# Fp32 Winograd matmul with gated LoRA experts and per-sequence adapter matmuls

A Trainium2 kernel in Tile, and a series of changes to it. Each change is traced through the code, then its result is given.

The kernel multiplies 2048 tokens by a 1024 × 1024 weight with the Winograd form of Strassen's scheme, one call of opening or product per block product, each of which applies the scheme a second time and, for some of its own products, a third time in what is called a leaf. TensorE accumulates into three two-bank pairs and two single banks of PSUM. VectorE forms most of the operand sums and evicts together with ScalarE, and DMAs with accumulate form some sums of x blocks and join block results. Top-two gates scale the LoRA activations hT, which are transposed into hg and used as extra matmul operands, and a last loop applies one adapter matrix per sequence. Much of the VectorE work is held in a Python list called queue: ahead emits what a modelled clock says is ready, force emits what a matmul needs, and the order of emission is the order in which dependences between instructions are recorded.

## The inputs

The reference program's inputs, by name, type and shape:

~~~text
x: float32 [8, 256, 1024]
itok_B_0_7: int32 [8]
itok_B_0_15: int32 [8]
L0_cond_W: float32 [1024, 1024]
L0_cond_Wr: float32 [8, 1024]
L0_cond_A: float32 [8, 16, 1024]
L0_cond_B: float32 [8, 1024, 16]
L1_cond_weight: float32 [16, 1024, 1024]
~~~

## The kernel

This version passes the check below.

~~~python
from contextlib import ExitStack
import concourse.bass as bass
import concourse.tile as tile
from concourse import mybir
from concourse.bass import ts
from concourse.masks import make_identity
from concourse._compat import with_exitstack
F32 = mybir.dt.float32
I32 = mybir.dt.int32
AF = mybir.ActivationFunctionType
ALU = mybir.AluOpType
AX = mybir.AxisListType
PSUM = bass.MemoryType.PSUM
P = 128
NE = 8
LANG_BIAS = 5.0
SCALING = 2.0
NEG = -3.0e38
WARM = 6
@with_exitstack
def kernel_body(
    ctx: ExitStack,
    tc: tile.TileContext,
    xT: bass.AP,
    lang: bass.AP,
    adapt: bass.AP,
    w11T: bass.AP,
    wT: bass.AP,
    awT: bass.AP,
    bT: bass.AP,
    w1: bass.AP,
    out: bass.AP,
):
    nc = tc.nc
    D = O = 1024
    E = NE
    ER = awT.shape[2] - E
    EA = ER + E
    R = ER // E
    NB = lang.shape[1]
    NAD = w1.shape[0]
    S = 256
    KC = D // P
    KH = KC // 2
    TH = NB * S // 2
    TQ = TH // 2
    OG = O // 2
    OQ = OG // 2
    C = TH // P
    CQ = C // 2
    SH = S // 2
    const = ctx.enter_context(tc.tile_pool(name="const", bufs=1))
    blocks = ctx.enter_context(tc.tile_pool(name="blocks", bufs=1))
    sub1 = ctx.enter_context(tc.tile_pool(name="sub1", bufs=1))
    sub2 = ctx.enter_context(tc.tile_pool(name="sub2", bufs=2))
    sub3 = ctx.enter_context(tc.tile_pool(name="sub3", bufs=1))
    psum = ctx.enter_context(tc.tile_pool(name="psum", bufs=1, space=PSUM))
    IJ = ("11", "12", "21", "22")
    xb = {ij: blocks.tile([P, KH, TH], F32, name=f"x{ij}") for ij in IJ}
    yb = {ij: blocks.tile([P, KH, TH], F32, name=f"y{ij}") for ij in IJ}
    wb = {ij: blocks.tile([P, KH, OG], F32, name=f"w{ij}") for ij in IJ}
    def flat(blk):
        return blk.rearrange("p k n -> p (k n)")
    def pair(name, n):
        return psum.tile([P, 2, TQ], F32, name=name, tag=f"pair{n}")
    def single(name, n):
        return psum.tile([P, TQ], F32, name=name, tag=f"single{n}")
    def halves(pair_):
        return [pair_[:, v, :] for v in range(2)]
    def singles(name):
        return [single(f"{name}{v}", v) for v in range(2)]
    role = [0, 1, 2]
    def roles(name):
        a, x, b = role
        role[:] = [x, b, a]
        return lambda which: pair(f"{which}_{name}", dict(A=a, X=x, B=b)[which])
    def yq(ij):
        return flat(yb[ij]).rearrange("p (q m n) -> p q m n", q=4, m=2)
    def xk(k, j, c):
        return xb[f"{k // KH + 1}{j+1}"][:, k % KH, c * TQ : (c + 1) * TQ]
    aw_sb = flat(yb["12"])[:, : KC * EA].rearrange("p (k e) -> p k e", k=KC)
    hT = [flat(yb["22"])[:, j * C * ER : (j + 1) * C * ER].rearrange("p (c e) -> p c e", c=C) for j in range(2)]
    small = {}
    def rtile(shape, tag):
        if tag not in small:
            n = 1
            for s in shape[1:]:
                n *= s
            at = small.get(None, KC * EA)
            small[None] = at + n
            t = flat(yb["12"])[:, at : at + n]
            small[tag] = t if len(shape) == 2 else t.rearrange("p (c e) -> p c e", c=shape[1])
        return small[tag]
    b_sb = const.tile([ER, O], F32, name="b_sb")
    ids = const.tile([1, 2, NB], I32, name="ids")
    def load_x(queue, i, j, c, k0, k1):
        queue.dma_start(
            xb[f"{i+1}{j+1}"][:, k0:k1, c * TQ : (c + 1) * TQ], xT[i, j, c, k0:k1].rearrange("k p n -> p k n")
        )
    def load_w(i, j):
        nc.sync.dma_start(wb[f"{i+1}{j+1}"], wT[2 * i + j - 1])
    def load_w11(queue, h, k0, k1):
        queue.dma_start(
            wb["11"][:, k0:k1, h * OQ : (h + 1) * OQ], w11T[h, k0:k1].rearrange("k p n -> p k n")
        )
    def load_aw(queue, k0, k1):
        queue.dma_start(aw_sb[:, k0:k1, :], awT[k0:k1].rearrange("k p e -> p k e"))
    load_w11(nc.scalar, 0, 2, 3)
    load_x(nc.sync, 0, 0, 0, 2, 3)
    load_aw(nc.scalar, 2, 4)
    load_x(nc.sync, 0, 0, 0, 3, 4)
    load_w11(nc.scalar, 0, 3, 4)
    load_x(nc.sync, 0, 0, 0, 0, 1)
    load_w11(nc.scalar, 0, 0, 2)
    load_x(nc.sync, 0, 0, 0, 1, 2)
    load_aw(nc.scalar, 0, 2)
    load_w11(nc.sync, 1, 0, 4)
    load_x(nc.sync, 0, 0, 1, 0, 2)
    load_x(nc.sync, 0, 0, 1, 2, 4)
    load_aw(nc.sync, 4, 8)
    load_x(nc.sync, 1, 0, 0, 0, 4)
    load_x(nc.sync, 1, 0, 1, 0, 4)
    load_x(nc.sync, 0, 1, 0, 0, 4)
    load_x(nc.sync, 1, 1, 0, 0, 4)
    load_x(nc.sync, 0, 1, 1, 0, 4)
    load_x(nc.sync, 1, 1, 1, 0, 4)
    load_w(0, 1)
    nc.sync.dma_start(b_sb, bT)
    load_w(1, 1)
    load_w(1, 0)
    ident = const.tile([P, P], F32, name="ident")
    make_identity(nc, ident)
    desc_i = const.tile([P, E], I32, name="desc_i")
    nc.gpsimd.iota(desc_i, pattern=[[-1, E]], base=E, channel_multiplier=0)
    ecol_i = const.tile([P, E], I32, name="ecol_i")
    nc.gpsimd.iota(ecol_i, pattern=[[1, E]], base=0, channel_multiplier=0)
    desc = const.tile([P, E], F32, name="desc")
    nc.vector.tensor_copy(desc, desc_i)
    ecol = const.tile([P, E], F32, name="ecol")
    nc.vector.tensor_copy(ecol, ecol_i)
    nc.gpsimd.dma_start(ids[:, 0, :], lang)
    nc.gpsimd.dma_start(ids[:, 1, :], adapt)
    ids_f = const.tile([1, 2 * NB], F32, name="ids_f")
    bias = const.tile([P, NB, E], F32, name="bias")
    aid_i = const.tile([1, NB], I32, name="aid_i")
    ones = const.tile([1, P], F32, name="ones")
    nc.vector.memset(ones, 1.0)
    def use_ids(wide):
        nc.vector.tensor_tensor(
            bias,
            wide.unsqueeze(2).to_broadcast([P, NB, E]),
            ecol.unsqueeze(1).to_broadcast([P, NB, E]),
            ALU.is_equal,
        )
        nc.vector.tensor_scalar(bias, bias, LANG_BIAS, None, ALU.mult)
    def use_adapter_ids():
        nc.vector.tensor_copy(ids_f, ids.rearrange("o t b -> o (t b)"))
        wrap = const.tile([1, NB], F32, name="wrap")
        nc.vector.tensor_scalar(wrap, ids_f[:, NB:], 0.0, float(NAD), ALU.is_lt, ALU.mult)
        nc.vector.tensor_tensor(wrap, ids_f[:, NB:], wrap, ALU.add)
        nc.vector.tensor_scalar(aid_i, wrap, 0.0, float(NAD - 1), ALU.max, ALU.min)
    def copy(out_, x, scale=1.0):
        if scale == 1.0:
            nc.scalar.copy(out_, x)
        else:
            nc.scalar.activation(out_, x, AF.Copy, scale=scale)
    def tt(out_, x, y, op):
        nc.vector.tensor_tensor(out_, x, y, op)
    def add(out_, x, y):
        tt(out_, x, y, ALU.add)
    def minus(out_, x, y):
        tt(out_, x, y, ALU.subtract)
    def add_identity(blk, k0=0, k1=KH):
        d = bass.AP(blk.tensor, blk.offset + k0 * (OG + P), [blk.ap[0], [OG + P, k1 - k0], [1, P]])
        add(d, d, ident.unsqueeze(1).to_broadcast([P, k1 - k0, P]))
    hg = [const.tile([ER, 2, TQ], F32, name=f"hg{j}") for j in range(2)]
    lg = [rtile([P, C, E], f"lg{j}") for j in range(2)]
    gate8 = {}
    projected = {}
    def project(j, c, banks=None, some=range(KC), first=True, last=True):
        if first:
            projected[j, c] = banks
        ps = projected[j, c]
        for k in some:
            for r in range(CQ):
                v, u = divmod(r, 2)
                nc.tensor.matmul(
                    ps[v][:, u * EA : (u + 1) * EA],
                    lhsT=xk(k, j, c)[:, ts(r, P)],
                    rhs=aw_sb[:, k, :],
                    start=(first and k == some[0] and u == 0),
                    stop=(last and k == some[-1]),
                    skip_group_check=True,
                )
    def take(j, c):
        ps = projected[j, c]
        b0 = (2 * j + c) * (CQ // 2)
        for v in range(2):
            two = slice(c * CQ + 2 * v, c * CQ + 2 * v + 2)
            h = ps[v][:, : 2 * EA].rearrange("p (u e) -> p u e", u=2)
            add(lg[j][:, two, :], h[:, :, ER:], bias[:, b0 + v, :].unsqueeze(1).to_broadcast([P, 2, E]))
            nc.scalar.copy(hT[j][:, two, :], h[:, :, :ER])
    def first_max(src, j, n):
        m = rtile([P, C], f"m{n}")
        place = rtile([P, C, E], f"place{n}")
        first = rtile([P, C], f"first{n}")
        hot = rtile([P, C, E], f"hot{n}")
        wide = [P, C, E]
        return m, hot, [
            lambda: nc.vector.tensor_reduce(m, src, AX.X, ALU.max),
            lambda: tt(place, src, m.unsqueeze(2).to_broadcast(wide), ALU.is_equal),
            lambda: tt(place, place, desc.unsqueeze(1).to_broadcast(wide), ALU.mult),
            lambda: nc.vector.tensor_reduce(first, place, AX.X, ALU.max),
            lambda: tt(hot, place, first.unsqueeze(2).to_broadcast(wide), ALU.is_equal),
        ]
    def gating(j):
        m1, hot1, ops1 = first_max(lg[j], j, 1)
        rest = rtile([P, C, E], "rest")
        m2, hot2, ops2 = first_max(rest, j, 2)
        dm = rtile([P, C], "dm")
        ex = rtile([P, C], "ex")
        den = rtile([P, C], "den")
        g1 = rtile([P, C], "g1")
        g2 = rtile([P, C], "g2")
        wide = [P, C, E]
        def onto_h():
            h = hT[j].rearrange("p c (e r) -> p (c e) r", r=R)
            g = hot1.rearrange("p c e -> p (c e)").unsqueeze(2).to_broadcast([P, C * E, R])
            tt(h, h, g, ALU.mult)
        ops = ops1 + [
            lambda: nc.vector.scalar_tensor_tensor(rest, hot1, NEG, lg[j], ALU.mult, ALU.add)
        ] + ops2 + [
            lambda: minus(dm, m2, m1),
            lambda: nc.scalar.activation(ex, dm, AF.Exp),
            lambda: nc.vector.tensor_scalar(den, ex, 1.0, None, ALU.add),
            lambda: nc.vector.reciprocal(g1, den),
            lambda: nc.vector.tensor_scalar(g1, g1, SCALING, None, ALU.mult),
            lambda: tt(g2, g1, ex, ALU.mult),
            lambda: tt(hot1, hot1, g1.unsqueeze(2).to_broadcast(wide), ALU.mult),
            lambda: tt(hot2, hot2, g2.unsqueeze(2).to_broadcast(wide), ALU.mult),
            lambda: add(hot1, hot1, hot2),
        ]
        return [(0.26, f) for f in ops] + [(us(2 * TQ), onto_h)]
    def turn(j, banks):
        for n in range(C):
            nc.tensor.transpose(banks[n // CQ][:, ts(n % CQ, P)], hT[j][:, n, :], ident)
        for c, ps_g in enumerate(banks):
            copy(hg[j][:, c, :], ps_g, -1.0 if j else 1.0)
    bdiff = const.tile([ER, OG + 3 * OQ], F32, name="bdiff")
    def b_differences():
        minus(bdiff[:, :OG], b_sb[:, :OG], b_sb[:, OG:])
        for n, x in enumerate((b_sb[:, :OG], b_sb[:, OG:], bdiff[:, :OG])):
            minus(bdiff[:, OG + n * OQ : OG + (n + 1) * OQ], x[:, :OQ], x[:, OQ:])
    def b_part(rows):
        x = (b_sb[:, :OG], b_sb[:, OG:], bdiff[:, :OG])[rows]
        return x[:, :OQ], x[:, OQ:], bdiff[:, OG + rows * OQ : OG + (rows + 1) * OQ]
    now = {"pe": 0.0, "dve": 0.0}
    events = {}
    queue = []
    done = {}
    hold = [""]
    def us(n):
        return (n + 66) / 960
    def vec(t, fn, key=None):
        fn()
        now["dve"] += t
        done[key] = now["dve"] + 0.1
    def event(name, later=0.0):
        events[name] = now["pe"] + later
    def free(q):
        return max((events[w] for w in q[1]), default=0.0) if all(w in events for w in q[1]) else None
    def ahead(until):
        while now["dve"] < until:
            may = [
                (t, i)
                for i, t in enumerate(map(free, queue))
                if t is not None and t < until and queue[i][2][0] in (hold[0] or queue[i][2][0])
            ]
            ready = [i for t, i in may if t <= now["dve"]]
            if ready:
                t, _, key, fn = queue.pop(ready[0])
                vec(t, fn, key)
            elif may:
                now["dve"] = min(may)[0]
            else:
                return
    def force(key):
        if key not in done:
            n = [q[2] for q in queue].index(key)
            for q in [q for q in queue[: n + 1] if free(q) is not None]:
                queue.remove(q)
                now["dve"] = max(now["dve"], free(q))
                vec(q[0], q[3], q[2])
        assert key in done, key
        now["pe"] = max(now["pe"], done[key] + 0.1)
    def after(t, fn, key=None):
        ahead(now["pe"])
        now["dve"] = max(now["dve"], now["pe"] + 0.2)
        vec(t, fn, key)
    def block_sums(fn, out_, x, y, n, what=(), name=None):
        w = KH // n
        cut = lambda t, c: t[:, c * w : (c + 1) * w, :]
        size = out_.shape[2] * w
        return [
            (us(size), what, f"{name}{c}", lambda c=c: fn(cut(out_, c), cut(x, c), cut(y, c))) for c in range(n)
        ]
    def w_sum(fn, out_, x, y, what=(), name=None):
        return block_sums(fn, wb[out_], wb[x], wb[y], 2, what, name)
    subs = {}
    NQ = TQ // 2
    spare = lambda at, n: flat(xb["11"])[:, at : at + n]
    def third(key, leaf, lhs, rhs, place, what):
        ra = lambda i, j: lhs()[:, j, ts(i, P)]
        rb = lambda i, j: rhs()[:, i, ts(j, NQ)]
        n0, n1 = slice(0, NQ), slice(NQ, TQ)
        t, own = {}, {}
        at = {"r13": 0, "r2": P, "r4": 2 * P, "q13": 3 * P, "q2": 3 * P + NQ, "q4": 3 * P + 2 * NQ}
        me = f"{key}:L{leaf}"
        def op(name, tag, fn, x, y, what):
            width = P if name[0] == "r" else NQ
            def run():
                if place == 0:
                    t[name] = sub3.tile([P, width], F32, name=f"{name}_{key}{leaf}", tag=tag)
                elif place == 3:
                    t[name] = flat(yb["12"])[:, 2048 + at[tag] : 2048 + at[tag] + width]
                else:
                    t[name] = spare(1536 + (place - 1) * 1152 + at[tag], width)
                fn(t[name], *(t[v] if isinstance(v, str) else v() for v in (x, y)))
            return us(width), what, f"{me}.{name}", run
        A, B = (lambda i, j: lambda: ra(i, j)), (lambda i, j: lambda: rb(i, j))
        ops = [
            op("r1", "r13", add, A(1, 0), A(1, 1), what),
            op("q1", "q13", minus, B(0, 1), B(0, 0), what),
            op("r2", "r2", minus, "r1", A(0, 0), what),
            op("q2", "q2", minus, B(1, 1), "q1", what),
            op("r4", "r4", minus, A(0, 1), "r2", what),
            op("q4", "q4", minus, B(1, 0), "q2", what),
        ]
        ops3 = [
            op("r3", "r13", minus, A(0, 0), A(1, 0), (f"{me}.5",)),
            op("q3", "q13", minus, B(1, 1), B(0, 1), (f"{me}.5",)),
        ]
        def piece(n, acc=None, banks=None, fresh=False):
            if n in (1, 5):
                own[n] = (single(f"P{n}_{key}{leaf}", n // 5) if banks is None else banks[n // 5])[:, n0]
            for x in {3: ("r4",), 4: ("q4",), 5: ("r1", "q1"), 6: ("r2", "q2", "P1"), 7: ("r3", "q3", "P6")}.get(n, ()):
                force(f"{me}.{x}")
            out_, l, r = {
                1: lambda: (own[1], ra(0, 0), rb(0, 0)),
                2: lambda: (acc[:, 0, n0], ra(0, 1), rb(1, 0)),
                3: lambda: (acc[:, 0, n1], t["r4"], rb(1, 1)),
                4: lambda: (acc[:, 1, n0], ra(1, 1), t["q4"]),
                5: lambda: (own[5], t["r1"], t["q1"]),
                6: lambda: (own[1], t["r2"], t["q2"]),
                7: lambda: (own[1], t["r3"], t["q3"]),
            }[n]()
            nc.tensor.matmul(out_, lhsT=l, rhs=r, start=(n in (1, 5) or fresh and n in (2, 4)), stop=True, skip_group_check=True)
            now["pe"] += 0.432
            event(f"{me}.{n}", 0.2)
        def take(n, dest, base=None, sub=False):
            cut = lambda v: {1: v[:, 0, n0], 6: v[:, 0, n1], 5: v[:, :, n1]}[n]
            if n == 7:
                cut = lambda v: v[:, 1, :].rearrange("p (j n) -> p j n", j=2)
            src = own[5 if n == 5 else 1]
            if n in (5, 7):
                src = src.unsqueeze(1).to_broadcast([P, 2, NQ])
            evict(NQ if n in (1, 6) else TQ, cut(dest), src, None if base is None else cut(base), f"{me}.P{n}", sub)
        return ops, ops3, piece, take
    def make_subs(key, w, x, leaves=(), what=(), last=(), place=0, early=False):
        before = (f"{last}:P7",) if last else ()
        leaf2 = what + ((f"{last}:L2.7",) if last else ())
        def a(i, j):
            return wb[w][:, 2 * j : 2 * j + 2, i * OQ : (i + 1) * OQ]
        def b(i, j):
            return xb[x][:, 2 * i : 2 * i + 2, j * TQ : (j + 1) * TQ]
        t = {}
        def op(name, fn, x, y, what):
            pool = sub2 if name[1] == "2" else sub1
            width = OQ if name[0] == "s" else TQ
            def run():
                if place and name[1] == "1":
                    at = 0 if name[0] == "s" else 512
                    t[name] = spare(at, 2 * width).rearrange("p (k n) -> p k n", k=2)
                else:
                    t[name] = pool.tile([P, 2, width], F32, name=f"{name}_{key}", tag=name)
                fn(t[name], *(t[v] if isinstance(v, str) else v for v in (x, y)))
            return us(2 * width), what, f"{key}.{name}", run
        late = [
            (us(2 * OQ), (f"{key}:P6",), f"{key}.s4", lambda: minus(t["s2"], a(0, 1), t["s2"])),
            (us(2 * TQ), (f"{key}:P6",), f"{key}.t4", lambda: minus(t["t2"], b(1, 0), t["t2"])),
        ]
        deep = {}
        if 2 in leaves:
            deep[2] = third(key, 2, lambda: a(0, 1), lambda: b(1, 0), 0, leaf2)
        if 3 in leaves:
            deep[3] = third(key, 3, lambda: t["s2"], lambda: b(1, 1), 1, (f"{key}:P6",))
        if 4 in leaves:
            deep[4] = third(key, 4, lambda: a(1, 1), lambda: t["t2"], 3 if early else 2, (f"{key}:P6",))
        subs[key] = (a, b, t, late, deep)
        return [
            op("s1", add, a(1, 0), a(1, 1), what),
            op("t1", minus, b(0, 1), b(0, 0), what),
            op("s2", minus, "s1", a(0, 0), what),
            op("t2", minus, b(1, 1), "t1", what),
        ] + (deep[2][0] if 2 in leaves else []) + [
            op("s3", minus, a(0, 0), a(1, 0), what + before),
            op("t3", minus, b(1, 1), b(0, 1), what + before),
        ]
    def evict(n, dest, acc, base=None, key=None, sub=False):
        if base is None:
            copy(dest, acc, -1.0 if sub else 1.0)
            done[key] = now["pe"] + us(n) + 0.2
        else:
            after(us(n), lambda: minus(dest, base, acc) if sub else add(dest, acc, base), key)
    def multiply(up=None, tokens=None):
        def mm(acc, lhs, rhs, first=False, rows=None, c=0, part=(0, 1), ms=(0, 1), need=()):
            for key in need:
                force(key)
            steps = [(lhs[:, k, ts(m, P)], rhs[:, k, :], m) for k in part for m in ms] if part else []
            if up is not None and rows is not None:
                steps += [(up[rows][:, ts(m, P)], hg[tokens][:, c, :], m) for m in ms]
            for i, (l, r, m) in enumerate(steps):
                nc.tensor.matmul(
                    acc[:, m, :],
                    lhsT=l,
                    rhs=r,
                    start=(first and i < len(ms)),
                    stop=(i >= len(steps) - len(ms)),
                    skip_group_check=True,
                )
                now["pe"] += 0.859
        return mm
    def opening(key, dest):
        idle = pair("idle", 2)
        for i in range(WARM):
            nc.tensor.matmul(idle[:, 0, :P], lhsT=ident, rhs=ident, start=True, stop=True)
        mm = multiply()
        ops = make_subs(key, "11", "11")
        sums_of = [ops[i][3] for i in range(6)]
        a, b, t, late, _ = subs.pop(key)
        X = pair(f"X_{key}", 0)
        A = pair(f"A_{key}", 1)
        add_identity(wb["11"], 0, 2)
        mm(X, a(0, 1), b(1, 0), True, part=(0,))
        project(0, 0, singles("ps_h_0_0"), (2,), last=False)
        mm(X, a(0, 1), b(1, 0), part=(1,))
        nc.scalar.copy(dest[:, 0], X)
        project(0, 0, None, (3,), False, False)
        mm(A, a(0, 0), b(0, 0), True, part=(0,))
        project(0, 0, None, (0,), False, False)
        mm(A, a(0, 0), b(0, 0), part=(1,))
        project(0, 0, None, (1,), False, False)
        use_adapter_ids()
        add_identity(wb["11"], 2, 4)
        for f in sums_of[:4]:
            f()
        q1, q2, q3 = (dest[:, q] for q in (1, 2, 3))
        ops, ops3, piece, out = third(key, 5, lambda: t["s1"], lambda: t["t1"], 0, ())
        for o in ops[:2]:
            vec(o[0], o[3], o[2])
        add(dest[:, 0], A, dest[:, 0])
        wide = pair("ids_wide", 2)[:, 0, :NB]
        nc.tensor.matmul(wide, lhsT=ones, rhs=ids_f[:, :NB], start=True, stop=True)
        use_ids(wide)
        own = halves(pair(f"P5_{key}", 0))
        B = pair(f"B_{key}", 2)
        def both(n):
            out(n, q3)
            out(n, q1)
        def add_B(q):
            for m, n in ((0, 2 * NQ), (1, NQ)):
                add(q[:, m, :n], B[:, m, :n], q[:, m, :n])
        piece(1, banks=own)
        piece(5, banks=own)
        both(1)
        mm(A, t["s2"], t["t2"])
        event(f"{key}:P6")
        for o in ops[2:]:
            vec(o[0], o[3], o[2])
        for f in sums_of[4:]:
            f()
        for o in ops3:
            vec(o[0], o[3], o[2])
        late[0][3]()
        next_leaf = third(key, 3, lambda: t["s2"], lambda: b(1, 1), 3, ())
        for o in next_leaf[0]:
            vec(o[0], o[3], o[2])
        late[1][3]()
        piece(6)
        both(6)
        for n in (2, 3, 4):
            piece(n, B, fresh=True)
        project(0, 0, None, (KH,), False, False)
        piece(7)
        both(7)
        add(q1, A, q1)
        for q in (q3, q1):
            out(5, q, q)
        add_B(q3)
        project(0, 0, None, range(KH + 1, KC), False)
        take(0, 0)
        ops, ops3, piece, out = next_leaf
        mm(A, t["s3"], t["t3"])
        add(dest[:, 3], A, dest[:, 3])
        quarter = halves(pair("ps_h_0_1", 0))
        chunk = lambda k: project(0, 1, quarter, (k,), k == 0, k == KC - 1)
        chunk(0)
        piece(1)
        out(1, q1, q1)
        piece(5)
        for o in ops3:
            vec(o[0], o[3], o[2])
        chunk(1)
        piece(6)
        out(6, q1, q1)
        next_leaf = third(key, 4, lambda: a(1, 1), lambda: t["t2"], 0, ())
        for o in next_leaf[0]:
            vec(o[0], o[3], o[2])
        chunk(2)
        for n in (2, 3, 4):
            piece(n, B)
        chunk(3)
        piece(7)
        out(7, q1, q1)
        last_out = out
        ops, ops3, piece, out = next_leaf
        last_out(5, q1, q1)
        add_B(q1)
        chunk(4)
        chunk(5)
        piece(1)
        out(1, q2)
        piece(5)
        for o in ops3:
            vec(o[0], o[3], o[2])
        chunk(6)
        piece(6)
        out(6, q2)
        for n in (2, 3, 4):
            piece(n, A)
        chunk(7)
        piece(7)
        out(7, q2)
        add_identity(wb["22"])
        for f in w_sum(minus, "21", "22", "21"):
            f[3]()
        b_differences()
        out(5, q2, q2)
        add(q2, A, q2)
    def product(key, base, dest, lora=None, tokens=None, sub=False, joined=None, between=None):
        a, b, t, late, deep = subs.pop(key)
        mm = multiply(dict(zip("01d", b_part(lora))) if lora is not None else None, tokens)
        new = roles(key)
        old = [base[:, q] if base is not None else None for q in range(4)]
        at = [dest[:, q] for q in range(4)]
        K = lambda *names: [f"{key}.{n}" for n in names]
        def put(q, acc, more=False, name=None):
            evict(2 * TQ, at[q], acc, at[q] if more else old[q], f"{key}.{name}", sub)
        def join(q):
            if joined is not None:
                y, x = joined
                nc.gpsimd.dma_start(y[:, q], x[:, q], accum_op=ALU.add)
                events[f"{key}:join{q}"] = now["dve"] + 8.0
        own = list(deep[2][1]) if 2 in deep else []
        own += late[:1] + (deep[3][0] if 3 in deep else []) + late[1:] + (deep[4][0] if 4 in deep else [])
        own += (deep[3][1] if 3 in deep else []) + (deep[4][1] if 4 in deep else [])
        queue[:0] = own
        A = new("A")
        mm(A, a(0, 0), b(0, 0), True)
        X = new("X")
        nc.scalar.copy(X, A)
        if 2 in deep:
            _, _, piece, take = deep[2]
            piece(1)
            take(1, at[0], old[0], sub)
            B = new("B")
            mm(B, t["s1"], t["t1"], True, "1", 1, ms=(0,), need=K("s1", "t1"))
            piece(5)
            mm(A, t["s2"], t["t2"], need=K("s2", "t2"))
            event(f"{key}:P6", 0.2)
            put(1, A, name="A6")
            piece(6)
            take(6, at[0], old[0], sub)
            mm(B, t["s1"], t["t1"], True, "1", 1, ms=(1,))
            put(3, B, name="B5")
            for n in (2, 3, 4):
                piece(n, X)
            mm(X, None, None, False, "0", 0, part=())
            piece(7)
            take(7, at[0], old[0], sub)
            take(5, at[0], at[0], sub)
            put(0, X, True, "X2")
        else:
            B = new("B")
            mm(B, t["s1"], t["t1"], True, "1", 1, need=K("s1", "t1"))
            put(3, B, name="B5")
            mm(A, t["s2"], t["t2"], need=K("s2", "t2"))
            event(f"{key}:P6", 0.2)
            put(1, A, name="A6")
            mm(X, a(0, 1), b(1, 0), False, "0", 0)
            put(0, X, name="X2")
        join(0)
        mm(A, t["s3"], t["t3"], need=K("s3", "t3", "A6"))
        event(f"{key}:P7", 0.2)
        put(3, A, True, "A7")
        join(3)
        if 4 in deep:
            _, _, piece4, take4 = deep[4]
            piece4(1)
            take4(1, at[2], old[2], sub)
        if between is not None:
            between(X)
        if 3 in deep:
            hold[0] = key
            _, _, piece, take = deep[3]
            force(f"{key}.X2")
            piece(1, banks=halves(X))
            take(1, at[1], at[1], sub)
            force(f"{key}.B5")
            mm(B, None, None, False, "d", 1, part=())
            piece(5, banks=halves(X))
            if 4 in deep:
                piece4(5)
            piece(6)
            take(6, at[1], at[1], sub)
            if 4 in deep:
                piece4(6)
                take4(6, at[2], old[2], sub)
            for n in (2, 3, 4):
                piece(n, B)
            piece(7)
            take(7, at[1], at[1], sub)
            take(5, at[1], at[1], sub)
            if 4 in deep:
                force(f"{key}.A7")
                mm(A, None, None, False, "1", 0, part=())
        elif 4 in deep:
            mm(B, t["s2"], b(1, 1), False, "d", 1, ms=(0,), need=K("s4", "B5"))
            piece4(5)
            mm(B, t["s2"], b(1, 1), False, "d", 1, ms=(1,))
            piece4(6)
            take4(6, at[2], old[2], sub)
        else:
            mm(B, t["s2"], b(1, 1), False, "d", 1, need=K("s4", "B5"))
        put(1, B, True, "B3")
        join(1)
        if 4 in deep:
            if 3 not in deep:
                force(f"{key}.A7")
                mm(A, None, None, False, "1", 0, part=())
            for n in (2, 3, 4):
                piece4(n, A)
            piece4(7)
            take4(7, at[2], old[2], sub)
            take4(5, at[2], at[2], sub)
            put(2, A, True, "A4")
        else:
            mm(A, a(1, 1), t["t2"], False, "1", 0, need=K("t4", "A7"))
            put(2, A, name="A4")
        join(2)
        hold[0] = ""
        ahead(now["pe"])
    todo = []
    def pump(place, last=7):
        share = sum(t[0] for t in todo) / (last - place + 1)
        i = 0
        while i < len(todo) and (share > 0.3 or place == last):
            if todo[i][1] > place:
                i += 1
                continue
            t, _, fn = todo.pop(i)
            fn()
            share -= t
    def pieces(fn, out_, x, y, n):
        return [(t, 0, f) for t, _, _, f in block_sums(fn, out_, x, y, n)]
    half_of = lambda ij, i: flat(xb[ij])[:, i * KH * OG : (i + 1) * KH * OG].rearrange(
        "p (k n) -> p k n", k=KH
    )
    rawset = [
        {"12": half_of("12", 0), "22": half_of("12", 1), "11": wb["12"], "21": wb["11"], "t": wb["21"]},
        {"12": half_of("21", 0), "11": half_of("21", 1), "22": half_of("22", 0), "21": half_of("22", 1), "t": wb["22"]},
    ]
    s_last = []
    syset = [
        [lambda i=i: spare(i * 512, 512) for i in range(3)] + [lambda: s_last[0]],
        [lambda i=i: spare(1536 + i * 512, 512) for i in range(4)],
    ]
    sums, adapter = {}, {}
    order = [b for b in range(NB // 2, NB)] + [b for b in range(NB // 2)]
    def load_w1(u, *which):
        if u >= NB:
            return
        if u not in adapter:
            b = order[u]
            adapter[u] = nc.sync.value_load(aid_i[0:1, b : b + 1], min_val=0, max_val=NAD - 1)
        for ij in which:
            i, g = int(ij[0]) - 1, int(ij[1]) - 1
            nc.sync.dma_start(
                rawset[u % 2][ij], w1[bass.ds(adapter[u], 1), g, i].rearrange("a p k n -> p (a k) n")
            )
    def prep_w1(u, first):
        v = rawset[u % 2]
        return (
            [(0.69, first, lambda: add_identity(v["11"])), (0.69, first, lambda: add_identity(v["22"]))]
            + [(t[0], first, t[2]) for t in pieces(minus, v["12"], v["12"], v["11"], 2)]
            + [(t[0], first, t[2]) for t in pieces(minus, v["t"], v["22"], v["12"], 2)]
        )
    def yhalf(b):
        j, r = divmod(b, NB // 2)
        c, s = divmod(r, 2)
        def half(i, k):
            v = yq(f"{k+1}{j+1}").rearrange("p (r c) m n -> p r c m n", c=2)[:, :, c]
            return v[:, :, :, s * S + i * SH : s * S + (i + 1) * SH]
        return half
    def prep_y(u):
        half = yhalf(order[u])
        if not s_last:
            s_last.append(sub1.tile([P, 512], F32, name="s_last", tag="s3"))
        sums[u] = [t().rearrange("p (r m n) -> p r m n", r=2, m=2) for t in syset[u % 2]]
        s1, s2, s3, s4 = sums[u]
        return [
            (0.69, 0, lambda: add(s1, half(1, 0), half(1, 1))),
            (0.69, 0, lambda: minus(s2, s1, half(0, 0))),
            (0.69, 0, lambda: minus(s3, half(0, 0), half(1, 0))),
            (0.69, 0, lambda: minus(s4, half(0, 1), s2)),
        ]
    def adapt(u):
        b = order[u]
        half = yhalf(b)
        s1, s2, s3, s4 = sums[u]
        w = rawset[u % 2]
        accs = {}
        new = roles(f"1_{u}")
        def mm(name, lhs, rhs, first=False):
            if first:
                accs[name] = new(name)[:, 0, :]
            for k in range(KH):
                nc.tensor.matmul(
                    accs[name],
                    lhsT=lhs[:, k // 2, k % 2, :],
                    rhs=rhs[:, k, :],
                    start=(first and k == 0),
                    stop=(k == KH - 1),
                    skip_group_check=True,
                )
            return accs[name]
        def store(i, o0=0, o1=O, queue=nc.sync):
            r = b * S + i * SH
            queue.dma_start(out[r : r + SH, o0:o1], z[i][:, o0:o1])
        z = [
            pool.tile([P, O], F32, name=f"z_{u}_{i}", tag=tag)
            for i, (pool, tag) in enumerate(((sub1, "t1"), (sub1, "t3")) if u % 2 else ((sub2, "t2"), (sub2, "t2")))
        ]
        c11, c12, c21, c22 = (z[i][:, ts(j, OG)] for i in range(2) for j in range(2))
        if u + 1 == NB:
            adapt_last(half, sums[u], w, z, mm, store)
            return
        neg = b >= NB // 2
        join = minus if neg else add
        def onto(dest, acc):
            join(dest, dest, acc)
        def first(dest, acc):
            copy(dest, acc, -1.0 if neg else 1.0)
        first(c11, mm("A", half(0, 0), w["11"], True))
        for t in pieces(minus, w["11"], w["t"], w["11"], 2):
            t[2]()
        pump(1)
        first(c22, mm("B", s1, w["12"], True))
        load_w1(u + 2, "12")
        pump(2)
        first(c12, mm("A", s2, w["t"]))
        for t in pieces(minus, w["t"], w["21"], w["t"], 2):
            t[2]()
        pump(3)
        onto(c11, mm("X", half(0, 1), w["21"], True))
        load_w1(u + 2, "21")
        pump(4)
        onto(c22, mm("A", s3, w["11"]))
        load_w1(u + 2, "11")
        pump(5)
        onto(c12, mm("B", s4, w["22"]))
        store(0)
        load_w1(u + 2, "22")
        pump(6)
        first(c21, mm("A", half(1, 1), w["t"]))
        store(1)
        pump(7)
    def adapt_last(half, sy, w, z, mm, store):
        s1, s2, s3, s4 = sy
        m = OG // 2
        accs = [t[:, :m] for t in singles("A_last")]
        c11, c12, c21, c22 = (z[i][:, ts(j, OG)] for i in range(2) for j in range(2))
        def in_two(lhs, rhs, first=False):
            for v, acc in enumerate(accs):
                for k in range(KH):
                    nc.tensor.matmul(
                        acc,
                        lhsT=lhs[:, k // 2, k % 2, :],
                        rhs=rhs[:, k, ts(v, m)],
                        start=(first and k == 0),
                        stop=(k == KH - 1),
                        skip_group_check=True,
                    )
                yield ts(v, m), acc
        for o, acc in in_two(half(0, 0), w["11"], True):
            copy(c11[:, o], acc)
        for t in pieces(minus, w["11"], w["t"], w["11"], 2):
            t[2]()
        copy(c22, mm("B", s1, w["12"], True))
        for o, acc in in_two(s2, w["t"]):
            copy(c12[:, o], acc)
        for t in pieces(minus, w["t"], w["21"], w["t"], 2):
            t[2]()
        add(c11, mm("X", half(0, 1), w["21"], True), c11)
        for o, acc in in_two(s3, w["11"]):
            add(c22[:, o], acc, c22[:, o])
        store(1, OG, O)
        add(c12, mm("B", s4, w["22"]), c12)
        store(0)
        ends = in_two(half(1, 1), w["t"])
        o, acc = next(ends)
        nc.vector.tensor_copy(c21[:, o], acc)
        store(1, 0, m)
        o, acc = next(ends)
        nc.scalar.copy(c21[:, o], acc)
        store(1, m, OG, nc.scalar)
    ctx.enter_context(tc.manual_schedule())
    y11, y12, y21, y22 = (yq(ij) for ij in IJ)
    def run(ops):
        for o in ops:
            vec(o[0], o[3], o[2])
    def add_x(out_, x, k0=0, k1=KH):
        nc.gpsimd.dma_start(xb[out_][:, k0:k1], xb[x][:, k0:k1], accum_op=ALU.add)
    def add_raw(out_, i, j):
        for c in range(2):
            nc.gpsimd.dma_start(
                xb[out_][:, :, c * TQ : (c + 1) * TQ], xT[i, j, c].rearrange("k p n -> p k n"), accum_op=ALU.add
            )
    def raw(out_, i, j):
        for c in range(2):
            nc.sync.dma_start(xb[out_][:, :, c * TQ : (c + 1) * TQ], xT[i, j, c].rearrange("k p n -> p k n"))
    opening("1", y21)
    done.clear()
    now["pe"], now["dve"] = 0.0, 6.0
    after(0.4, lambda: take(0, 1))
    for i, (t, f) in enumerate(gating(0)):
        vec(t, f, "gates0")
    project(1, 0, halves(pair("ps_h_1_0", 2)))
    now["pe"] += 7.5
    subs2 = make_subs("2", "12", "21", (2, 4), early=True)
    run(subs2[:2])
    after(0.4, lambda: take(1, 0))
    run(subs2[2:])
    project(1, 1, singles("ps_h_1_1"))
    now["pe"] += 7.5
    force("gates0")
    turn(0, halves(pair("ps_g_0", 2)))
    after(0.4, lambda: take(1, 1))
    now["pe"] += 1.8
    for k in (0, 2):
        add_x("12", "11", k, k + 2)
    event("T1", 17.0)
    for k in (0, 2):
        add_x("22", "12", k, k + 2)
    event("T2", 30.0)
    queue += [(t, (), f"gate{i}", f) for i, (t, f) in enumerate(gating(1))]
    gates = queue[-1][2]
    queue += make_subs("5", "21", "12", (2, 3, 4), ("T1",), "2", 1)
    def turn_1(X):
        force(gates)
        turn(1, halves(X))
        now["pe"] += 1.8
    product("2", y21, y11, 0, 0, between=turn_1)
    raw("21", 0, 1)
    add_raw("21", 1, 1)
    event("T3", 30.0)
    queue += w_sum(add, "11", "21", "11", (), "S2")
    queue += make_subs("6", "11", "22", (2, 4), ("T2",), "5", 0)
    queue += w_sum(minus, "12", "11", "12", (), "S4")
    product("5", None, y22, 1, 1)
    raw("12", 1, 1)
    event("x22", 14.0)
    queue += make_subs("3", "12", "12", (2, 4), ("x22",), "6", 1)
    product("6", y21, y21, sub=True)
    add_raw("22", 1, 0)
    event("T4", 20.0)
    queue += w_sum(minus, "21", "11", "22", (), "S3")
    queue += make_subs("7", "21", "21", (2,), ("T3",), "3", 0)
    product("3", y22, y12, 2, 1, joined=(y12, y21))
    load_w1(0, "21", "12", "22", "11")
    event("w0", 18.0)
    queue += make_subs("4", "22", "22", (2, 3, 4), ("T4",), "7", 1)
    product("7", y21, y21, joined=(y22, y21))
    queue += [(t, ("w0",), f"4.w{i}", f) for i, (t, _, f) in enumerate(prep_w1(0, 0))]
    y0 = []
    def prep_y0(i):
        y0[:] = y0 or prep_y(0)
        y0[i][2]()
    queue += [(0.6, ("4:P7", "7:join2"), f"4.y{i}", lambda i=i: prep_y0(i)) for i in range(4)]
    product("4", y21, y21, 1, 0)
    for q in list(queue):
        q[3]()
    load_w1(1, "22", "12", "11", "21")
    role[1:] = role[2], role[1]
    for u in range(NB):
        if u + 1 < NB:
            todo += prep_y(u + 1)
            todo += prep_w1(u + 1, 4)
        adapt(u)
def kernel(
    x,
    itok_B_0_7,
    itok_B_0_15,
    L0_cond_W,
    L0_cond_Wr,
    L0_cond_A,
    L0_cond_B,
    L1_cond_weight,
):
    import numpy as np
    import concourse.bacc as bacc
    from concourse.bass_utils import run_bass_kernel_spmd
    x, W, Wr, A, Bm, W1 = (
        np.asarray(v) for v in (x, L0_cond_W, L0_cond_Wr, L0_cond_A, L0_cond_B, L1_cond_weight)
    )
    NB, S, D = x.shape
    O = W.shape[0]
    E, R, _ = A.shape
    def k_major(m):
        return m.T.reshape(D // P, P, m.shape[0])
    arrays = {
        "xT": x.reshape(2, 2, 512, 2, 4, P).transpose(3, 0, 1, 4, 5, 2),
        "lang": np.asarray(itok_B_0_7).reshape(1, NB),
        "adapt": np.asarray(itok_B_0_15).reshape(1, NB),
        "w11T": W[:512, :512].reshape(2, 256, 4, P).transpose(0, 2, 3, 1),
        "wT": W.reshape(2, 512, 2, 4, P).transpose(0, 2, 4, 3, 1).reshape(4, P, 4, 512)[1:],
        "awT": np.concatenate([k_major(A.reshape(E * R, D)), k_major(Wr)], 2),
        "bT": Bm.transpose(0, 2, 1).reshape(E * R, O),
        "w1": W1.reshape(-1, 2, O // 2, 2, 4, P).transpose(0, 1, 3, 5, 4, 2),
    }
    arrays = {f"{n}_dram": np.ascontiguousarray(a) for n, a in arrays.items()}
    nc = bacc.Bacc("TRN2", target_bir_lowering=False, num_devices=1)
    args = [
        nc.dram_tensor(n, a.shape, mybir.dt.from_np(a.dtype), kind="ExternalInput").ap()
        for n, a in arrays.items()
    ]
    args.append(nc.dram_tensor("out_dram", (NB * S, O), F32, kind="ExternalOutput").ap())
    with tile.TileContext(nc) as tc:
        kernel_body(tc, *args)
    r = run_bass_kernel_spmd(nc, [arrays], core_ids=[0])
    return r.results[0]["out_dram"].reshape(NB, S, O)
~~~

## The check

Each version is built for the chip and then run in the instruction-level simulator with its race detector on. The run must end, and the outputs must be finite and agree with the reference within bounds. A version can fail by a data race (a PSUM bank conflict among them), a semaphore race, a deadlock, NaN or inf, wrong values, a read of memory that it has not written, or a refusal by the build. The simulator fills memory that was never written with NaN and refuses most reads of bytes that still belong to an earlier tile. Tile gives a tile its slot at its first write; tiles of one tag take their slots in the order in which the code first writes them, while other ready work may be reordered; a deadlock over slots is found when the kernel is built.

## Change 1, to the kernel above

~~~diff
--- before.py
+++ after.py
@@ -80,6 +80,8 @@
         return xb[f"{k // KH + 1}{j+1}"][:, k % KH, c * TQ : (c + 1) * TQ]
     aw_sb = flat(yb["12"])[:, : KC * EA].rearrange("p (k e) -> p k e", k=KC)
     hT = [flat(yb["22"])[:, j * C * ER : (j + 1) * C * ER].rearrange("p (c e) -> p c e", c=C) for j in range(2)]
+    QS = P // 4
+    squares = [flat(yb["22"])[:, (2 + j) * C * ER : (3 + j) * C * ER] for j in range(2)]
     small = {}
     def rtile(shape, tag):
         if tag not in small:
@@ -173,7 +175,7 @@
     def add_identity(blk, k0=0, k1=KH):
         d = bass.AP(blk.tensor, blk.offset + k0 * (OG + P), [blk.ap[0], [OG + P, k1 - k0], [1, P]])
         add(d, d, ident.unsqueeze(1).to_broadcast([P, k1 - k0, P]))
-    hg = [const.tile([ER, 2, TQ], F32, name=f"hg{j}") for j in range(2)]
+    hg = [const.tile([ER, 4, C, QS], F32, name=f"hg{j}") for j in range(2)]
     lg = [rtile([P, C, E], f"lg{j}") for j in range(2)]
     gate8 = {}
     projected = {}
@@ -234,18 +236,23 @@
             lambda: nc.scalar.activation(ex, dm, AF.Exp),
             lambda: nc.vector.tensor_scalar(den, ex, 1.0, None, ALU.add),
             lambda: nc.vector.reciprocal(g1, den),
-            lambda: nc.vector.tensor_scalar(g1, g1, SCALING, None, ALU.mult),
+            lambda: nc.vector.tensor_scalar(g1, g1, -SCALING if j else SCALING, None, ALU.mult),
             lambda: tt(g2, g1, ex, ALU.mult),
             lambda: tt(hot1, hot1, g1.unsqueeze(2).to_broadcast(wide), ALU.mult),
             lambda: tt(hot2, hot2, g2.unsqueeze(2).to_broadcast(wide), ALU.mult),
             lambda: add(hot1, hot1, hot2),
         ]
-        return [(0.26, f) for f in ops] + [(us(2 * TQ), onto_h)]
-    def turn(j, banks):
-        for n in range(C):
-            nc.tensor.transpose(banks[n // CQ][:, ts(n % CQ, P)], hT[j][:, n, :], ident)
-        for c, ps_g in enumerate(banks):
-            copy(hg[j][:, c, :], ps_g, -1.0 if j else 1.0)
+        return [(0.26, f) for f in ops] + [(us(2 * TQ), onto_h), (us(2 * TQ), lambda: turn(j))]
+    def turn(j):
+        nc.vector.transpose(squares[j], hT[j].rearrange("p n (b r) -> p b n r", b=4))
+        v = squares[j].rearrange("p (b n) -> p b n", b=4)
+        for a in range(4):
+            for b in range(4):
+                nc.sync.dma_start(
+                    hg[j][b * QS : (b + 1) * QS, a].rearrange("p n q -> p (n q)"), v[a * QS : (a + 1) * QS, b]
+                )
+    def turned(j, c):
+        return hg[j][:, :, c * CQ : (c + 1) * CQ, :].rearrange("p a n q -> p n a q")
     bdiff = const.tile([ER, OG + 3 * OQ], F32, name="bdiff")
     def b_differences():
         minus(bdiff[:, :OG], b_sb[:, :OG], b_sb[:, OG:])
@@ -264,7 +271,7 @@
     def vec(t, fn, key=None):
         fn()
         now["dve"] += t
-        done[key] = now["dve"] + 0.1
+        done[key] = events[key] = now["dve"] + 0.1
     def event(name, later=0.0):
         events[name] = now["pe"] + later
     def free(q):
@@ -337,8 +344,8 @@
             op("q4", "q4", minus, B(1, 0), "q2", what),
         ]
         ops3 = [
-            op("r3", "r13", minus, A(0, 0), A(1, 0), (f"{me}.5",)),
-            op("q3", "q13", minus, B(1, 1), B(0, 1), (f"{me}.5",)),
+            op("r3", "r13", minus, A(0, 0), A(1, 0), (f"{me}.5", f"{me}.r2")),
+            op("q3", "q13", minus, B(1, 1), B(0, 1), (f"{me}.5", f"{me}.q2")),
         ]
         def piece(n, acc=None, banks=None, fresh=False):
             if n in (1, 5):
@@ -418,7 +425,7 @@
                 force(key)
             steps = [(lhs[:, k, ts(m, P)], rhs[:, k, :], m) for k in part for m in ms] if part else []
             if up is not None and rows is not None:
-                steps += [(up[rows][:, ts(m, P)], hg[tokens][:, c, :], m) for m in ms]
+                steps += [(up[rows][:, ts(m, P)], turned(tokens, c), m) for m in ms]
             for i, (l, r, m) in enumerate(steps):
                 nc.tensor.matmul(
                     acc[:, m, :],
@@ -547,7 +554,7 @@
         b_differences()
         out(5, q2, q2)
         add(q2, A, q2)
-    def product(key, base, dest, lora=None, tokens=None, sub=False, joined=None, between=None):
+    def product(key, base, dest, lora=None, tokens=None, sub=False, joined=None):
         a, b, t, late, deep = subs.pop(key)
         mm = multiply(dict(zip("01d", b_part(lora))) if lora is not None else None, tokens)
         new = roles(key)
@@ -608,8 +615,6 @@
             _, _, piece4, take4 = deep[4]
             piece4(1)
             take4(1, at[2], old[2], sub)
-        if between is not None:
-            between(X)
         if 3 in deep:
             hold[0] = key
             _, _, piece, take = deep[3]
@@ -854,9 +859,7 @@
     project(1, 1, singles("ps_h_1_1"))
     now["pe"] += 7.5
     force("gates0")
-    turn(0, halves(pair("ps_g_0", 2)))
     after(0.4, lambda: take(1, 1))
-    now["pe"] += 1.8
     for k in (0, 2):
         add_x("12", "11", k, k + 2)
     event("T1", 17.0)
@@ -864,13 +867,8 @@
         add_x("22", "12", k, k + 2)
     event("T2", 30.0)
     queue += [(t, (), f"gate{i}", f) for i, (t, f) in enumerate(gating(1))]
-    gates = queue[-1][2]
     queue += make_subs("5", "21", "12", (2, 3, 4), ("T1",), "2", 1)
-    def turn_1(X):
-        force(gates)
-        turn(1, halves(X))
-        now["pe"] += 1.8
-    product("2", y21, y11, 0, 0, between=turn_1)
+    product("2", y21, y11, 0, 0)
     raw("21", 0, 1)
     add_raw("21", 1, 1)
     event("T3", 30.0)
~~~

The change replaces the TensorE transposes of hT through PSUM with a VectorE block transpose into squares and sixteen DMAs per group into hg, moves the sign into g1, and adds queue conditions for r3 and q3. Two things are to be checked: whether turned delivers each token in the column order the products expect, and whether turn(1) is emitted before product "5" reads hg[1] and overwrites yb["22"].

The input view of `nc.vector.transpose` has columns ordered b, n, r. The Trainium skill's page "VectorE: DVE Perf Modes" says this engine transposes 32×32 blocks independently, so `squares[j][32a+r, 256b+32n+q]` holds `hT[j][32a+q, n, 32b+r]`. The sixteen DMAs place it at `hg[j][32b+r, a, n, q]`. `turned` reorders to n, a, q: column 128n+32a+q, which is token order, and 4·4·32 = 512 columns. The minus of group 1 enters through `-SCALING` in g1, and g2 inherits it.

The gate entries have condition `()` and stand ahead of every "5." entry that make_subs queues. ahead takes the first ready entry and force runs all free entries up to its key, so turn(1) precedes "5.s1", which `need=K("s1", "t1")` demands before the first read of hg[1]. The one write to yb["22"] that product "5" makes before that demand is `take(1, at[0], old[0], sub)`: floats 0–255, inside hT[0], already transposed. hT[1] is 1024–2047 and squares[1] is 3072–4095.

r3 and q3 now also wait for the events of r2 and q2, so their place at the queue's front cannot overtake those readers of r1 and q1.

Verdict: it passes the check.

Result: the version passed the check.

## Change 2, on top of change 1

~~~diff
--- before.py
+++ after.py
@@ -425,7 +425,7 @@
                 force(key)
             steps = [(lhs[:, k, ts(m, P)], rhs[:, k, :], m) for k in part for m in ms] if part else []
             if up is not None and rows is not None:
-                steps += [(up[rows][:, ts(m, P)], turned(tokens, c), m) for m in ms]
+                steps += [(up[rows][:, ts(m, P)], hg[tokens][:, c, :], m) for m in ms]
             for i, (l, r, m) in enumerate(steps):
                 nc.tensor.matmul(
                     acc[:, m, :],
@@ -571,17 +571,21 @@
         own = list(deep[2][1]) if 2 in deep else []
         own += late[:1] + (deep[3][0] if 3 in deep else []) + late[1:] + (deep[4][0] if 4 in deep else [])
         own += (deep[3][1] if 3 in deep else []) + (deep[4][1] if 4 in deep else [])
-        queue[:0] = own
+        rest = list(queue)
+        queue[:] = [q for q in rest if q[2].startswith(key)] + own + [q for q in rest if not q[2].startswith(key)]
         A = new("A")
         mm(A, a(0, 0), b(0, 0), True)
         X = new("X")
         nc.scalar.copy(X, A)
         if 2 in deep:
             _, _, piece, take = deep[2]
+            B = new("B")
+            if key == "2":
+                mm(B, t["s1"], t["t1"], True, "1", 1, ms=(0,), need=K("s1", "t1"))
             piece(1)
             take(1, at[0], old[0], sub)
-            B = new("B")
-            mm(B, t["s1"], t["t1"], True, "1", 1, ms=(0,), need=K("s1", "t1"))
+            if key != "2":
+                mm(B, t["s1"], t["t1"], True, "1", 1, ms=(0,), need=K("s1", "t1"))
             piece(5)
             mm(A, t["s2"], t["t2"], need=K("s2", "t2"))
             event(f"{key}:P6", 0.2)
@@ -860,6 +864,8 @@
     now["pe"] += 7.5
     force("gates0")
     after(0.4, lambda: take(1, 1))
+    landed = const.tile([ER, 4], F32, name="landed")
+    nc.gpsimd.tensor_copy(landed, hg[0][:, :, 0, 0])
     for k in (0, 2):
         add_x("12", "11", k, k + 2)
     event("T1", 17.0)
@@ -894,7 +900,7 @@
     def prep_y0(i):
         y0[:] = y0 or prep_y(0)
         y0[i][2]()
-    queue += [(0.6, ("4:P7", "7:join2"), f"4.y{i}", lambda i=i: prep_y0(i)) for i in range(4)]
+    queue += [(0.6, ("4:L3.7", "7:join2"), f"4.y{i}", lambda i=i: prep_y0(i)) for i in range(4)]
     product("4", y21, y21, 1, 0)
     for q in list(queue):
         q[3]()
~~~

The change reorders the queue in product, moves one B matmul for key "2", adds a GpSimd copy into landed, alters the condition for prep_y0, and indexes hg[tokens][:, c, :] in place of turned. Two things are to be checked: whether that hg slice holds the TQ tokens that acc[:, m, :] needs, and whether prep_y0 writes its buffers only after product "4" has finished reading them.

`hg[j]` is declared `[ER, 4, C, QS]`, that is 128 partitions by 4 by 8 by 32. The index `hg[tokens][:, c, :]` fixes the axis of size 4, the 32-token block a, and leaves 8·32 = 256 columns: tokens 32c to 32c+31 of all eight chunks. The output `acc[:, m, :]` comes from a `[P, 2, TQ]` pair and has 512 columns, the four whole chunks of quarter c.

The first matmul to use the slice is in product "2". Its branch `if key == "2":` calls mm on B with rows "1", c=1 and `ms=(0,)`. The steps are two products of s1 and t1 with 512 columns each, then one of `up["1"]` with the slice: 256 moving columns against 512 output columns. A matmul writes one output column per moving column, so the build stops at this third step.

prep_y0 waits for "4:L3.7", recorded after product "4" has issued its matmuls on s1, t1 and s3, so its buffers are free by then. Product "4" follows product "2" in the code, and the build never gets that far.

Verdict: the build refuses it.

Result: the version was refused by the build.

~~~text
AssertionError: matmul output free dimension mismatch: expected 256 (rhs free dimension), but got 512
  line 953, in kernel: kernel_body(tc, *args)
  line 877, in kernel_body: product("2", y21, y11, 0, 0)
  line 584, in product: mm(B, t["s1"], t["t1"], True, "1", 1, ms=(0,), need=K("s1", "t1"))
  line 430, in mm: nc.tensor.matmul(
~~~

## Change 3, on top of change 1

~~~diff
--- before.py
+++ after.py
@@ -571,17 +571,21 @@
         own = list(deep[2][1]) if 2 in deep else []
         own += late[:1] + (deep[3][0] if 3 in deep else []) + late[1:] + (deep[4][0] if 4 in deep else [])
         own += (deep[3][1] if 3 in deep else []) + (deep[4][1] if 4 in deep else [])
-        queue[:0] = own
+        rest = list(queue)
+        queue[:] = [q for q in rest if q[2].startswith(key)] + own + [q for q in rest if not q[2].startswith(key)]
         A = new("A")
         mm(A, a(0, 0), b(0, 0), True)
         X = new("X")
         nc.scalar.copy(X, A)
         if 2 in deep:
             _, _, piece, take = deep[2]
+            B = new("B")
+            if key == "2":
+                mm(B, t["s1"], t["t1"], True, "1", 1, ms=(0,), need=K("s1", "t1"))
             piece(1)
             take(1, at[0], old[0], sub)
-            B = new("B")
-            mm(B, t["s1"], t["t1"], True, "1", 1, ms=(0,), need=K("s1", "t1"))
+            if key != "2":
+                mm(B, t["s1"], t["t1"], True, "1", 1, ms=(0,), need=K("s1", "t1"))
             piece(5)
             mm(A, t["s2"], t["t2"], need=K("s2", "t2"))
             event(f"{key}:P6", 0.2)
@@ -860,6 +864,8 @@
     now["pe"] += 7.5
     force("gates0")
     after(0.4, lambda: take(1, 1))
+    landed = const.tile([ER, 4], F32, name="landed")
+    nc.gpsimd.tensor_copy(landed, hg[0][:, :, 0, 0])
     for k in (0, 2):
         add_x("12", "11", k, k + 2)
     event("T1", 17.0)
@@ -894,7 +900,7 @@
     def prep_y0(i):
         y0[:] = y0 or prep_y(0)
         y0[i][2]()
-    queue += [(0.6, ("4:P7", "7:join2"), f"4.y{i}", lambda i=i: prep_y0(i)) for i in range(4)]
+    queue += [(0.6, ("4:L3.7", "7:join2"), f"4.y{i}", lambda i=i: prep_y0(i)) for i in range(4)]
     product("4", y21, y21, 1, 0)
     for q in list(queue):
         q[3]()
~~~

The change puts a product's queued operations ahead of its own list, moves the first B matmul of key "2" before piece(1), adds a GpSimd copy of hg[0] into landed, and conditions prep_y0 on "4:L3.7". Two things are to be checked: whether the new queue order emits every operand before its matmul, and whether prep_y0 overwrites only spare and "s3" bytes whose readers are already emitted.

The list is now the key's queued entries, then own, then the rest, so "5:L2.r2" stands before "5:L2.r3". s1 to t3 are emitted by run, ahead or an earlier force before the calls that take them as arguments, where `need=` only finds them done, and piece forces r and q. Gate entries would fall behind own, but product "2" empties them: at its `take4(6, ...)` the VectorE clock is 36.87, and the five left, with turn(1), run before "5.s1" under `ahead(41.65)`. Leaves 3 and 4 start without forcing s4 and t4. In product "5", "5:P6" is 55.61 and the ahead of `take(5, at[0], at[0], sub)` runs to 61.87, emitting t4 by 60.07. In the others the aheads from "B5" to `take(7, ...)` emit both. For key "2", s1, t1 and hg[0] come from `run(subs2[:2])` and turn(0); landed only reads hg[0].

prep_y0 writes floats 0–1535 of xb["11"] and the "s3" slot. Product "4" keeps s1 at 0–511, t1 at 512–1535, and s3 in that slot. Their last readers, the B matmuls and `mm(A, t["s3"], t["t3"], ...)`, come before piece(7) of leaf 3 records "4:L3.7". Leaf buffers start at 1536.

Verdict: it passes the check.

Result: the version passed the check.

## Change 4, on top of change 3

~~~diff
--- before.py
+++ after.py
@@ -248,9 +248,11 @@
         v = squares[j].rearrange("p (b n) -> p b n", b=4)
         for a in range(4):
             for b in range(4):
-                nc.sync.dma_start(
-                    hg[j][b * QS : (b + 1) * QS, a].rearrange("p n q -> p (n q)"), v[a * QS : (a + 1) * QS, b]
-                )
+                to = hg[j][b * QS : (b + 1) * QS, a].rearrange("p n q -> p (n q)")
+                if a != b:
+                    nc.sync.dma_start(to, v[a * QS : (a + 1) * QS, b])
+                else:
+                    nc.gpsimd.tensor_copy(to, v[a * QS : (a + 1) * QS, b])
     def turned(j, c):
         return hg[j][:, :, c * CQ : (c + 1) * CQ, :].rearrange("p a n q -> p n a q")
     bdiff = const.tile([ER, OG + 3 * OQ], F32, name="bdiff")
@@ -313,6 +315,12 @@
         ]
     def w_sum(fn, out_, x, y, what=(), name=None):
         return block_sums(fn, wb[out_], wb[x], wb[y], 2, what, name)
+    def negate_w(out_, x):
+        for c in (0, 2):
+            copy(wb[out_][:, c : c + 2], wb[x][:, c : c + 2], -1.0)
+    def add_w(out_, x):
+        for c in (0, 2):
+            nc.gpsimd.dma_start(wb[out_][:, c : c + 2], wb[x][:, c : c + 2], accum_op=ALU.add)
     subs = {}
     NQ = TQ // 2
     spare = lambda at, n: flat(xb["11"])[:, at : at + n]
@@ -420,9 +428,7 @@
         else:
             after(us(n), lambda: minus(dest, base, acc) if sub else add(dest, acc, base), key)
     def multiply(up=None, tokens=None):
-        def mm(acc, lhs, rhs, first=False, rows=None, c=0, part=(0, 1), ms=(0, 1), need=()):
-            for key in need:
-                force(key)
+        def mm(acc, lhs, rhs, first=False, rows=None, c=0, part=(0, 1), ms=(0, 1)):
             steps = [(lhs[:, k, ts(m, P)], rhs[:, k, :], m) for k in part for m in ms] if part else []
             if up is not None and rows is not None:
                 steps += [(up[rows][:, ts(m, P)], turned(tokens, c), m) for m in ms]
@@ -549,8 +555,7 @@
         piece(7)
         out(7, q2)
         add_identity(wb["22"])
-        for f in w_sum(minus, "21", "22", "21"):
-            f[3]()
+        negate_w("21", "21")
         b_differences()
         out(5, q2, q2)
         add(q2, A, q2)
@@ -560,7 +565,9 @@
         new = roles(key)
         old = [base[:, q] if base is not None else None for q in range(4)]
         at = [dest[:, q] for q in range(4)]
-        K = lambda *names: [f"{key}.{n}" for n in names]
+        def need(*names):
+            for n in names:
+                force(f"{key}.{n}")
         def put(q, acc, more=False, name=None):
             evict(2 * TQ, at[q], acc, at[q] if more else old[q], f"{key}.{name}", sub)
         def join(q):
@@ -581,18 +588,24 @@
             _, _, piece, take = deep[2]
             B = new("B")
             if key == "2":
-                mm(B, t["s1"], t["t1"], True, "1", 1, ms=(0,), need=K("s1", "t1"))
+                need("s1", "t1")
+                mm(B, t["s1"], t["t1"], True, ms=(0,))
             piece(1)
             take(1, at[0], old[0], sub)
+            up_late = key in ("2", "5")
             if key != "2":
-                mm(B, t["s1"], t["t1"], True, "1", 1, ms=(0,), need=K("s1", "t1"))
+                need("s1", "t1")
+                mm(B, t["s1"], t["t1"], True, None if up_late else "1", 1, ms=(0,))
             piece(5)
-            mm(A, t["s2"], t["t2"], need=K("s2", "t2"))
+            need("s2", "t2")
+            mm(A, t["s2"], t["t2"])
             event(f"{key}:P6", 0.2)
             put(1, A, name="A6")
             piece(6)
             take(6, at[0], old[0], sub)
             mm(B, t["s1"], t["t1"], True, "1", 1, ms=(1,))
+            if up_late:
+                mm(B, None, None, False, "1", 1, part=(), ms=(0,))
             put(3, B, name="B5")
             for n in (2, 3, 4):
                 piece(n, X)
@@ -603,15 +616,18 @@
             put(0, X, True, "X2")
         else:
             B = new("B")
-            mm(B, t["s1"], t["t1"], True, "1", 1, need=K("s1", "t1"))
+            need("s1", "t1")
+            mm(B, t["s1"], t["t1"], True, "1", 1)
             put(3, B, name="B5")
-            mm(A, t["s2"], t["t2"], need=K("s2", "t2"))
+            need("s2", "t2")
+            mm(A, t["s2"], t["t2"])
             event(f"{key}:P6", 0.2)
             put(1, A, name="A6")
             mm(X, a(0, 1), b(1, 0), False, "0", 0)
             put(0, X, name="X2")
         join(0)
-        mm(A, t["s3"], t["t3"], need=K("s3", "t3", "A6"))
+        need("s3", "t3", "A6")
+        mm(A, t["s3"], t["t3"])
         event(f"{key}:P7", 0.2)
         put(3, A, True, "A7")
         join(3)
@@ -644,13 +660,15 @@
                 force(f"{key}.A7")
                 mm(A, None, None, False, "1", 0, part=())
         elif 4 in deep:
-            mm(B, t["s2"], b(1, 1), False, "d", 1, ms=(0,), need=K("s4", "B5"))
+            need("s4", "B5")
+            mm(B, t["s2"], b(1, 1), False, "d", 1, ms=(0,))
             piece4(5)
             mm(B, t["s2"], b(1, 1), False, "d", 1, ms=(1,))
             piece4(6)
             take4(6, at[2], old[2], sub)
         else:
-            mm(B, t["s2"], b(1, 1), False, "d", 1, need=K("s4", "B5"))
+            need("s4", "B5")
+            mm(B, t["s2"], b(1, 1), False, "d", 1)
         put(1, B, True, "B3")
         join(1)
         if 4 in deep:
@@ -664,7 +682,8 @@
             take4(5, at[2], at[2], sub)
             put(2, A, True, "A4")
         else:
-            mm(A, a(1, 1), t["t2"], False, "1", 0, need=K("t4", "A7"))
+            need("t4", "A7")
+            mm(A, a(1, 1), t["t2"], False, "1", 0)
             put(2, A, name="A4")
         join(2)
         hold[0] = ""
@@ -849,8 +868,11 @@
         for c in range(2):
             nc.sync.dma_start(xb[out_][:, :, c * TQ : (c + 1) * TQ], xT[i, j, c].rearrange("k p n -> p k n"))
     opening("1", y21)
+    add_w("21", "22")
+    add_w("11", "21")
     done.clear()
     now["pe"], now["dve"] = 0.0, 6.0
+    event("S2", 16.0)
     after(0.4, lambda: take(0, 1))
     for i, (t, f) in enumerate(gating(0)):
         vec(t, f, "gates0")
@@ -875,6 +897,9 @@
     queue += [(t, (), f"gate{i}", f) for i, (t, f) in enumerate(gating(1))]
     queue += make_subs("5", "21", "12", (2, 3, 4), ("T1",), "2", 1)
     product("2", y21, y11, 0, 0)
+    negate_w("12", "12")
+    add_w("12", "11")
+    event("S4", 10.0)
     raw("21", 0, 1)
     add_raw("21", 1, 1)
     event("T3", 30.0)
@@ -900,7 +925,7 @@
     def prep_y0(i):
         y0[:] = y0 or prep_y(0)
         y0[i][2]()
-    queue += [(0.6, ("4:L3.7", "7:join2"), f"4.y{i}", lambda i=i: prep_y0(i)) for i in range(4)]
+    queue += [(0.6, ("4:P7", "7:join2"), f"4.y{i}", lambda i=i: prep_y0(i)) for i in range(4)]
     product("4", y21, y21, 1, 0)
     for q in list(queue):
         q[3]()
~~~

The change copies the diagonal blocks of hg on GpSimd, forms weight sums with negate_w and add_w, delays some adapter matmuls under up_late, and restores the "4:P7" condition. Two things are to be checked: whether wb["11"] and wb["12"] receive each sum exactly once alongside the queued w_sum entries, and whether both halves of B receive their "1" term exactly once before put reads B.

Call D the value of wb["22"] − wb["21"] and W11, W12 the blocks before any sum. `negate_w("21", "21")` and `add_w("21", "22")` leave wb["21"] = D, and `add_w("11", "21")` leaves wb["11"] = W11 + D. The line `queue += w_sum(add, "11", "21", "11", (), "S2")` is still there. Its two entries have the empty condition, so product "5" emits them in an ahead before "6.s1", and wb["11"] becomes W11 + 2D. Product "6" reads that.

After product "2", `negate_w("12", "12")` and `add_w("12", "11")` leave wb["12"] = W11 + D − W12, the finished sum. The queued "S4" entries then form wb["11"] − wb["12"] = (W11 + 2D) − (W11 + D − W12) = D + W12, and product "3" reads this. "S3" also subtracts from this wb["11"], which holds D twice, for product "7".

For B, keys "2" and "5" leave out the "1" term for m = 0, add it for m = 1, and add m = 0 by the `up_late` call before `put(3, B, name="B5")`. Keys "3" and "4" add each half once, and "6" and "7" have no such term. That place is right; the doubled weight sums make the outputs finite but wrong.

Verdict: it gives wrong values.

Result: the version gave wrong values.

~~~text
output 0 (8, 256, 1024): relative error 1.383e+00 (under 2e-2 is asked for); farthest at (4, 119, 364): -19.590280532836914 for -1.6842464208602905
~~~

## Change 5, on top of change 3

~~~diff
--- before.py
+++ after.py
@@ -579,13 +579,10 @@
         nc.scalar.copy(X, A)
         if 2 in deep:
             _, _, piece, take = deep[2]
-            B = new("B")
-            if key == "2":
-                mm(B, t["s1"], t["t1"], True, "1", 1, ms=(0,), need=K("s1", "t1"))
             piece(1)
             take(1, at[0], old[0], sub)
-            if key != "2":
-                mm(B, t["s1"], t["t1"], True, "1", 1, ms=(0,), need=K("s1", "t1"))
+            B = new("B")
+            mm(B, t["s1"], t["t1"], True, "1", 1, ms=(0,), need=K("s1", "t1"))
             piece(5)
             mm(A, t["s2"], t["t2"], need=K("s2", "t2"))
             event(f"{key}:P6", 0.2)
~~~

The change allocates B and issues its first matmul after piece(1) and take(1) for every key, key "2" included. Two things are to be checked: whether the PSUM slots of B and of the P1 single tile are free when each is first written in this order, and whether s1, t1 and hg[0] are written before the B matmul of key "2" reads them.

In product "2" roles gives A pair 0, X pair 1 and B pair 2. Pair 2 was last held by ps_h_1_0, whose reader `take(1, 0)` is emitted before the product. P1 of leaf 2 takes single0, last held by the first tile of `singles("ps_h_1_1")`, which `take(1, 1)` reads, also before the product. The two slots are distinct and both are free, so either may be written first. Every other key already issued its B matmul after `take(1, at[0], old[0], sub)`, and a tile gets its slot at its first write, so moving `B = new("B")` changes nothing there.

s1 and t1 of key "2" are emitted by `run(subs2[:2])`. hg[0] is filled by turn(0), the last entry of gating(0), run directly in the loop with key "gates0". Both precede the call of product "2".

The later issue shifts the modelled clock slightly. At `take4(6, ...)` of product "2" the clock is 36.87 with two gates of 0.26 and two of 1.135 left; its ahead runs to 41.65 and emits them, turn(1) included, before product "5" reads hg[1].

Verdict: it passes the check.

Result: the version passed the check.

## Change 6, on top of change 1

~~~diff
--- before.py
+++ after.py
@@ -271,7 +271,7 @@
     def vec(t, fn, key=None):
         fn()
         now["dve"] += t
-        done[key] = events[key] = now["dve"] + 0.1
+        done[key] = now["dve"] + 0.1
     def event(name, later=0.0):
         events[name] = now["pe"] + later
     def free(q):
@@ -344,8 +344,8 @@
             op("q4", "q4", minus, B(1, 0), "q2", what),
         ]
         ops3 = [
-            op("r3", "r13", minus, A(0, 0), A(1, 0), (f"{me}.5", f"{me}.r2")),
-            op("q3", "q13", minus, B(1, 1), B(0, 1), (f"{me}.5", f"{me}.q2")),
+            op("r3", "r13", minus, A(0, 0), A(1, 0), (f"{me}.5",)),
+            op("q3", "q13", minus, B(1, 1), B(0, 1), (f"{me}.5",)),
         ]
         def piece(n, acc=None, banks=None, fresh=False):
             if n in (1, 5):
~~~

The change stops vec from recording an event per key and leaves r3 and q3 conditioned on the leaf's fifth piece alone. Two things are to be checked: whether every remaining queue condition names an event that is still recorded, and whether r2 and q2 are emitted before r3 and q3 when product places its own list at the front of the queue.

The conditions that remain are names such as "T1" and "x22", the P6 and P7 names, leaf names with a piece number, and "7:join2". event and join record all of them; no condition names a vec key.

`queue[:0] = own` puts "5:L2.r3" and "5:L2.q3" in front, while r1 to q4 of that leaf stay behind in the make_subs entries. Product "2" does not reach those: the gates with turn(1) come first, and its last working ahead emits only "5.s2" and "5.t2", moving VectorE's clock from 43.41 to 45.15, past 45.10. Product "5" has no base, so its evictions up to piece(6) are copies that call no ahead. piece(5) forces r1 and q1 and records "5:L2.5". piece(6) calls force on "5:L2.r2", which runs each free entry from the front: r3 and q3 come first, and r2 only after the free entries of own.

r3 asks sub3 for tag "r13", bufs=1. r1 holds that slot and frees it once r2 has read it. `tc.manual_schedule()` keeps r2 behind r3 on VectorE, a strict FIFO in the Trainium skill's "PSUM — Partial Sum Buffer". r3 waits for r2 and r2 for r3.

Verdict: it deadlocks.

Result: the version deadlocked.

~~~text
DeadlockException: Deadlock detected!
Tile r3_52_651 (needed by I-652, InstTensorTensor from kernel.py::170) is waiting for a slot of tag 'r13' of pool 'sub3' (bufs=1); all of that tag's slots are held by r1_52_641.
If the tiles on a line above must be live at the same time, raise bufs= for their tag or give some of them another tag.
  line 946, in kernel: with tile.TileContext(nc) as tc:
~~~
